# A change to a kernel

A Trainium2 kernel in raw Bass. Each change is traced through the code before it is run; then its result is given, and at the end why.

## The inputs

From the reference program:

~~~python
kernel_name = 'mk_decoder_postln_d1_seqx_r4_c9a954'
~~~

The reference program's inputs, by name, type and shape:

~~~text
x: float32 [32, 128, 512]
ctx_2048: float32 [32, 128, 512]
L0_attn_in_proj_w: float32 [2192, 512]
L0_attn_conv_w: float32 [1152, 4]
L0_attn_conv_b: float32 [1152]
L0_attn_dt_bias: float32 [16]
L0_attn_A_log: float32 [16]
L0_attn_D: float32 [16]
L0_attn_norm_w: float32 [1024]
L0_attn_out_proj_w: float32 [512, 1024]
L0_xattn_Wq: float32 [512, 512]
L0_xattn_bq: float32 [512]
L0_xattn_Wk: float32 [512, 512]
L0_xattn_bk: float32 [512]
L0_xattn_Wv: float32 [512, 512]
L0_xattn_bv: float32 [512]
L0_xattn_Wo: float32 [512, 512]
L0_xattn_bo: float32 [512]
L0_ffn_w_gate: float32 [2048, 512]
L0_ffn_w_up: float32 [2048, 512]
L0_ffn_w_down: float32 [512, 2048]
~~~

## The kernel

This version passes the check below. Parts that the changes do not touch are left out, as marked.

~~~python
from contextlib import ExitStack
import concourse.bass as bass
from concourse import mybir
ALU = mybir.AluOpType
ACT = mybir.ActivationFunctionType
F32 = mybir.dt.float32
F32R = mybir.dt.float32r
BF16 = mybir.dt.bfloat16
AX_X = mybir.AxisListType.X
P = 128
SEQ = 128
GROUP = 4
D = 512
KD = D // P
COLS = GROUP * SEQ
E = 2 * D
HS, PS, NS = 16, 64, 64
ME = E // P
TAPS = 4
# ... lines 20 to 23 left out
LN_EPS, RMS_EPS, Q_EPS = 1e-5, 1e-6, 1e-5
class Chain:
    def __init__(self, eng, sem, per_group):
        self.eng, self.sem, self.per_group, self.g, self.n = eng, sem, per_group, 0, 0
    def group(self, g):
        self.g, self.n = g, 0
    def then_wait(self, instruction):
        instruction.then_inc(self.sem, 1)
        self.n += 1
        self.eng.wait_ge(self.sem, self.g * self.per_group + self.n)
    def end(self):
        assert self.n == self.per_group, (self.n, self.per_group)
def norm_stats(dve, chain, scrap, r, stats, mean_var):
    chain.then_wait(dve.bn_stats(stats, r))
    dve.memset(scrap, 0.0)
    chain.then_wait(dve.bn_aggr(mean_var, stats))
    return dve.tensor_scalar(mean_var[:, 1:2], mean_var[:, 1:2], LN_EPS, None, ALU.add)
def split(act, low, hi, lo, src, hi_done, lo_done, n):
    if act is not None:
        act.activation(hi, src, ACT.Copy).then_inc(hi_done, 1)
    if low is not None:
        low.wait_ge(hi_done, n)
        low.tensor_tensor(lo, src, hi.bitcast(F32), ALU.subtract).then_inc(lo_done, 1)
def matmul3(pe, out, lhs, rhs, start, stop):
    pe.matmul(out, lhs[0], rhs[0], start=start, stop=False)
    pe.matmul(out, lhs[0], rhs[1], start=False, stop=False)
    return pe.matmul(out, lhs[1], rhs[0], start=False, stop=stop)
def mamba_phase(nc, x, x_t, w_in_t, conv_w, conv_b, dt_bias, a_log, d_skip, norm_w, w_out_t, x1):
    n_groups = x.shape[0] // COLS
    GATE0, H0, B0, DT0 = 0, E, 2 * E, 2 * E + 2 * NS
# ... lines 54 to 65 stand in the diff
        def sb(name, shape, dt=F32):
            return ctx.enter_context(nc.sbuf_tensor(name, shape, dt))
        def ps(name, shape):
            return ctx.enter_context(nc.psum_tensor(name, shape, F32))
        def sem(name):
            return ctx.enter_context(nc.semaphore(name))
        w_in = [sb(n, [P, KD, PROJ], F32R) for n in ("w_in_hi", "w_in_lo")]
        w_out = sb("w_out", [P, ME, D])
        cw_h, cb_h = sb("cw_h", [P, ME, TAPS]), sb("cb_h", [P, ME])
# ... lines 75 to 110 stand in the diff
        w_hi_done, w_lo_done = sem("w_hi_done"), sem("w_lo_done")
        loaded_xt, loaded_xg = sem("loaded_xt"), [sem(f"loaded_xg{b}") for b in range(2)]
        x_hi_done, x_lo_done = sem("x_hi_done"), sem("x_lo_done")
        masks_set, a_ready0, w_out_scaled = sem("masks_set"), sem("a_ready0"), sem("w_out_scaled")
        halved = sem("halved")
        filled = {k: sem(f"{k}_filled") for k in per_group}
        z_done, bc_taps_done, h_taps_done, gate_done, g_m_done, hdt_done, ss_done, resid_done = (
            sem(n) for n in ("z_done", "bc_taps_done", "h_taps_done", "gate_done", "g_m_done", "hdt_done", "ss_done",
                             "resid_done"))
        read = {"dt": z_done, "bc": bc_taps_done, "h": h_taps_done, "gate": gate_done, "cb": g_m_done, "turn": hdt_done,
# ... lines 121 to 128 stand in the diff
        mt_done = sem("mt_done")
# ... lines 130 to 149 stand in the diff
        def groups(eng, parts):
            for what in FOR_NEXT:
                if what in parts:
                    parts[what](1, 0)
            def body(g, last):
                for what, j in ORDER:
                    if what in FOR_NEXT:
                        if what in parts and not last:
                            parts[what](g + 1, j)
                    elif what in parts:
                        parts[what](g, j)
# ... lines 161 to 167 stand in the diff
            for i, (lo, hi, src) in enumerate(w_parts):
                if act is not None:
                    act.wait_ge(loaded_w[i], 16)
                for k in range(KD):
                    split(act, low, w_in[0][:, k, lo:hi], w_in[1][:, k, lo:hi], src[:, k], w_hi_done, w_lo_done, i * KD + k + 1)
        block = ctx.enter_context(nc.Block())
        @block.sync
        def _(sp):
            for semaphore, share in shares:
                sp.sem_inc(semaphore, share)
            w_view = w_in_t.rearrange("(k p) n -> p k n", p=P)
            xt_view = x_t.rearrange("(k p) t -> p k t", p=P)
            for i, (lo, hi, dst) in enumerate(w_parts):
                sp.dma_start(dst, w_view[:, :, lo:hi]).then_inc(loaded_w[i], 16)
                if i == 0:
                    sp.dma_start(xt_raw[:], xt_view[:, :, 0:COLS]).then_inc(loaded_xt, 16)
            sp.dma_start(w_out[:], w_out_t.rearrange("(m p) n -> p m n", p=P)).then_inc(loaded_w[3], 16)
            x_view = x.rearrange("(n p) d -> p n d", p=P)
# ... lines 186 to 205 stand in the diff
                body(g, False)
            body(n_groups, True)
            for b in range(2):
                sp.wait_ge(x1_stored[b], (n_groups + 1) * GROUP // 2 * 16)
        @block.gpsimd
# ... lines 211 to 221 stand in the diff
            pool.affine_select(out=ident[:], in_=ident[:], compare_op=ALU.not_equal, fill=1.0, base=0,
                               pattern=[[-1, P]], channel_multiplier=1).then_inc(masks_set, 1)
            pool.wait_ge(masks_set, 5)
# ... lines 225 to 256 stand in the diff
                     (neg_a[:], a_log.partition_broadcast(P)),
                     (cw_bc[:], conv_w[E:E + 2 * NS, :].rearrange("(c p) k -> p c k", p=NS)),
                     (cb_bc[:], conv_b[E:E + 2 * NS].rearrange("(c p) -> p c", p=NS)),
                     (cw_h[:], conv_w[0:E, :].rearrange("(m p) k -> p m k", p=P)),
                     (cb_h[:], conv_b[0:E].rearrange("(m p) -> p m", p=P)),
                     (norm_col[:], norm_w.rearrange("(m p) -> p m", p=P)))
            with nc.allow_non_contiguous_dma(reason="small per-channel constants"):
                for dst, src in small:
                    act.dma_start(dst, src).then_inc(loaded_small, 16)
                for half in range(2):
                    act.dma_start(d_col[half * PS:(half + 1) * PS, :],
                                  d_skip.rearrange("(m a) -> a m", a=2)[half].partition_broadcast(PS)).then_inc(loaded_small, 16)
            act.wait_ge(loaded_small, 16 * (len(small) + 2))
            act.activation(neg_a[:], neg_a[:], ACT.Exp).then_inc(a_ready0, 1)
            def x_high(g, _):
                act.wait_ge(loaded_xt, g * 16 + 16)
                act.wait_ge(filled["gate"], g * ME)
                for k in range(KD):
# ... lines 275 to 282 stand in the diff
                wait_filled(act, g, "bc", 0)
                act.wait_ge(filled["cb"], g * GROUP)
                for i in range(2):
                    act.activation(bc_t[:, i], bank_of[("bc", 0)][i * NS:(i + 1) * NS, :], ACT.Identity, bias=cb_bc[:, i:i + 1],
                                   scale=cw_bc[:, i, TAPS - 1:TAPS]).then_inc(bc_tap, 1)
                act.wait_ge(h_ready, g * ME)
                for i in range(2):
                    act.wait_ge(bc_taps_done, g * 2 + i + 1)
                    act.activation(tanh[0:NS, i], bc_t[:, i], ACT.Tanh).then_inc(bc_tanh, 1)
            def h_tanh_of(g, m):
                act.wait_ge(h_taps_done, g * ME + m + 1)
                act.wait_ge(h_ready, g * ME + m - 1)
                act.activation(tanh[:, m % 2], h_t[:, m], ACT.Tanh).then_inc(h_tanh, 1)
            def h(g, m):
                if m == 0:
                    act.wait_ge(w_lo_done, 2 * KD)
                    act.wait_ge(bc_ready, g * 2 + 2)
                    for half in range(2):
                        act.wait_ge(y_read[half], g * GROUP)
                wait_filled(act, g, "h", m)
                act.activation(h_t[:, m], bank_of[("h", m)][:], ACT.Identity, bias=cb_h[:, m:m + 1],
                               scale=cw_h[:, m, TAPS - 1:TAPS]).then_inc(h_tap, 1)
                if m:
# ... lines 306 to 327 stand in the diff
                at, body = uses.index((kind, n)) - 4, g
                if kind in FOR_NEXT and isinstance(g, int) and g == 1:
# ... lines 330 to 336 stand in the diff
                    for kind_next, m in uses:
                        if kind_next in FOR_NEXT and bank_of[(kind_next, m)] is bank_of[(kind, n)] and (kind_next, m) != uses[at]:
                            pe.wait_ge(read[kind_next], (g + 1) * (2 if kind_next == "bc" else 1))
                what, i = uses[at]
                share = 2 if what == "bc" else per_group[what]
                of = body + 1 if what in FOR_NEXT else body
                pe.wait_ge(read[what], of * share + (2 if what == "bc" else i + 1))
                return bank_of[(kind, n)]
            def project(g, kind, n, lo):
                bank = fill(g, is_last(g) and kind not in FOR_NEXT, kind, n)
# ... lines 347 to 352 left out
            def time_steps(g, _):
                if isinstance(g, int) and g == 1:
                    pe.wait_ge(w_lo_done, KD)
                pe.wait_ge(x_lo_done, g * KD + KD)
                bank = fill(g, False, "dt", 0)
                for j in range(GROUP):
                    for k in range(KD):
                        mm = matmul3(pe, bank[:, j * HS:(j + 1) * HS], [t[:, k, j * SEQ:(j + 1) * SEQ] for t in xt],
                                     [w[:, k, DT0:PROJ] for w in w_in], k == 0, k == KD - 1)
                mm.then_inc(filled["dt"], 1)
            def bc(g, _):
                project(g, "bc", 0, B0)
            def h(g, m):
                if m == 0:
                    pe.wait_ge(w_lo_done, 2 * KD)
                project(g, "h", m, H0 + m * P)
            def gate(g, m):
# ... lines 370 to 381 stand in the diff
                pe.matmul(bank[:, 0:SEQ], bc_t[:, 0, t], bc_t[:, 1, t], start=True, stop=True).then_inc(filled["cb"], 1)
            def turn(g, j):
                if j == 0:
                    pe.wait_ge(h_ready, g * ME + ME)
                for half in range(2):
                    bank = fill(g, is_last(g), "turn", 2 * j + half)
                    for i in range(ME // 2):
                        mm = pe.transpose(bank[:, i * P:(i + 1) * P], h_t[:, half * ME // 2 + i, j * SEQ:(j + 1) * SEQ], ident[:])
                    mm.then_inc(filled["turn"], 1)
            def recur(g, j):
                pe.wait_ge(hdt_done, (g * GROUP + j + 1) * 2)
                for half in range(2):
                    pe.wait_ge(y_read[half], g * GROUP + j)
                    for i in range(ME // 2):
                        for odd in range(2):
                            n = (half * ME // 2 + i) * 2 + odd
                            if n % QH == 0:
                                pe.wait_ge(mt_done, (g * GROUP + j) * NQ + n // QH + 1)
# ... lines 400 to 411 stand in the diff
                for m in range(ME):
# ... lines 413 to 419 stand in the diff
            def bc16(t):
                return t.unsqueeze(1).to_broadcast([P, GROUP, HS])
            def time_steps(g, _):
                own_dt.group(g)
# ... lines 424 to 443 stand in the diff
                for shift in range(1, TAPS):
                    o = out[:, :, shift:]
                    ins = dve.scalar_tensor_tensor(o, src[:, :, 0:SEQ - shift], w[:, TAPS - 1 - shift:TAPS - shift], o,
                                                   ALU.mult, ALU.add)
                    if shift < TAPS - 1:
                        chain.then_wait(ins)
                return ins
            def silu(out, t, ready):
                dve.scalar_tensor_tensor(out, t, 1.0, out, ALU.add, ALU.mult).then_inc(ready, 1)
            def bc(g, _):
                own_bc.group(g)
                for i in range(2):
                    dve.wait_ge(bc_tap, g * 2 + i + 1)
                    taps(own_bc, bc_t[:, i], bank_of[("bc", 0)][i * NS:(i + 1) * NS, :], cw_bc[:, i]).then_inc(bc_taps_done, 1)
                for i in range(2):
                    dve.wait_ge(bc_tanh, g * 2 + i + 1)
                    silu(bc_t[:, i], tanh[0:NS, i], bc_ready)
                own_bc.end()
            def h_silu(g, m):
                dve.wait_ge(h_tanh, g * ME + m + 1)
                silu(h_t[:, m], tanh[:, m % 2], h_ready)
            def h(g, m):
                if m == 0:
                    own.group(g)
                dve.wait_ge(h_tap, g * ME + m + 1)
                taps(own, h_t[:, m], bank_of[("h", m)][:], cw_h[:, m]).then_inc(h_taps_done, 1)
# ... lines 470 to 481 stand in the diff
            def turn(g, j):
                dve.wait_ge(y_filled1[j % 2], g * 2 + j // 2)
                for half in range(2):
                    wait_filled(dve, g, "turn", 2 * j + half)
                    hh = slice(half * HS // 2, (half + 1) * HS // 2)
                    dve.tensor_tensor(hdt[:, j % 2, hh, :], bank_of[("turn", 2 * j + half)][:].rearrange("p (h c) -> p h c", c=PS),
                                      dt[:, j, hh].unsqueeze(2).to_broadcast([P, HS // 2, PS]), ALU.mult).then_inc(hdt_done, 1)
            def decays(g, j):
                dve.wait_ge(g_m_done, g * GROUP + j + 1)
                for q in range(NQ):
                    dve.wait_ge(exp_done[q], g * GROUP + j + 1)
                    dve.tensor_tensor(decay[:, j % 2, q], decay[:, j % 2, q],
# ... lines 494 to 499 stand in the diff
                        dve.wait_ge(y_filled1[j % 2], g * 2 + j // 2 + 1)
                    elif i == 0:
                        dve.wait_ge(y_filled0, g * GROUP + j + 1)
                    ins = dve.scalar_tensor_tensor(y_t[:, j % 2, m, :], h_t[:, m, j * SEQ:(j + 1) * SEQ],
# ... lines 504 to 523 stand in the diff
            dve.wait_ge(loaded_small, 16 * 9)
            dve.wait_ge(a_ready0, 1)
            for t in (cw_h, cb_h, cw_bc, cb_bc, norm_col):
                dve.tensor_scalar(t[:], t[:], 0.5, None, ALU.mult).then_inc(halved, 1)
            dve.tensor_scalar(neg_a[:], neg_a[:], -1.0, None, ALU.mult).then_inc(halved, 1)
            dve.wait_ge(halved, 6)
            split_weights(None, dve)
            dve.wait_ge(loaded_w[3], 16)
# ... lines 532 to 539 stand in the diff
    NB = SEQ // TB
    BQ = NB // 4
    RB = 16 * HA
    OUTSIDE = -1e30
    ctx = ExitStack()
    with ctx:
        def sb(name, shape, dt=F32):
            return ctx.enter_context(nc.sbuf_tensor(name, shape, dt))
        def ps(name, shape):
            return ctx.enter_context(nc.psum_tensor(name, shape, F32))
        def sem(name):
            return ctx.enter_context(nc.semaphore(name))
        w = {k: sb(f"w_{k}", [P, KD, D]) for k in "kvqo"}
        bias = {k: sb(f"b_{k}", [P, KD]) for k in "kvq"}
        bo_bc = sb("bo_bc", [P, D])
        identb, pair_mask = sb("identb", [P, P]), sb("pair_mask", [P, TB, HA])
        own_half = sb("own_half", [P, TB])
        minus_half_b, scrap = sb("minus_half_b", [P, 1]), sb("scrap_b", [P, 1])
# ... lines 558 to 570 left out
        stats, mean_var, rstd = sb("stats_b", [P, 6]), sb("mean_var_b", [P, 2, 2]), sb("rstd_b", [P, 2, 1])
# ... lines 572 to 582 left out
        scores_done, masked, shifted, exped, inv_done, normed, turned, v_turned, pv_done, pv_read = (
            sem(n) for n in ("scores_done", "masked", "shifted", "exped", "inv_done", "normed", "turned", "v_turned",
                             "pv_done", "pv_read"))
        xres_ready, resid_done, var_done, rstd_done, x2_done, dve_own = (
# ... lines 587 to 590 left out
        shares = [(t, 4) for t in (*filled.values(), *evac.values(), masked, shifted, exped, inv_done, normed, turned,
# ... lines 592 to 596 left out
        def groups(eng, step):
            step(1, True, False)
            with eng.Fori(2, n_groups + 1) as g:
                step(g, True, True)
            step(n_groups + 1, False, True)
        @block.sync
        def _(sp):
            for semaphore, share in shares:
                sp.sem_inc(semaphore, share)
            for k, view in (("k", wk_t), ("v", wv_t), ("q", wq_t), ("o", wo_t)):
                sp.dma_start(w[k][:], view.rearrange("(k p) n -> p k n", p=P)).then_inc(loaded, 16)
            with nc.allow_non_contiguous_dma(reason="small per-channel constants"):
                for k, view in (("k", bk), ("v", bv), ("q", bq)):
                    sp.dma_start(bias[k][:], view.rearrange("(m p) -> p m", p=P)).then_inc(loaded, 16)
                sp.dma_start(bo_bc[:], bo.partition_broadcast(P)).then_inc(loaded, 16)
            def step(g, now, before):
                def regroup(k, src):
                    sp.wait_ge(evac[k], g * 4 + 4)
                    for i in range(GROUP):
                        for j in range(GROUP):
                            to, of = slice(j * DA, (j + 1) * DA), slice(i * DA, (i + 1) * DA)
                            if k == "q":
                                dst, part = heads[k][to].rearrange("d a h b -> d (a h) b")[:, i::4, :], q_parts[of, j]
                            else:
                                dst, part = heads[k][to, i::4, :], src[of, :, j * SEQ:(j + 1) * SEQ]
                            sp.dma_start(dst, part).then_inc(regrouped[k], 16)
                if now:
                    sp.wait_ge(scores_done, g)
                    regroup("k", proj[0])
                    sp.wait_ge(v_turned, g)
                    regroup("v", proj[1])
                if before:
                    sp.wait_ge(pv_read, (g - 1) * 4 + 4)
                    sp.wait_ge(filled["o"], (g - 1) * 4)
# ... lines 631 to 636 left out
                if before:
                    for j in range(GROUP):
                        sp.wait_ge(x2_done, (g - 1) * GROUP + j + 1)
# ... lines 640 to 642 left out
            for b in range(2):
                sp.wait_ge(x2_stored[b], (n_groups + 1) * 32)
        @block.gpsimd
        def _(pool):
# ... lines 647 to 651 left out
            def step(g, now, before):
                if now:
                    pool.wait_ge(filled["v"], g * 4)
                    pool.dma_start(ctxt[:], ctx_t.rearrange("(k p) t -> p k t", p=P)[:, :, bass.ds((g - 1) * COLS, COLS)]).then_inc(loaded_ctx, 16)
                    pool.wait_ge(filled["t"], g * 4)
                    pool.dma_start(x1g[:], x1.rearrange("(n p) d -> p n d", p=P)[:, bass.ds((g - 1) * GROUP, GROUP), :]).then_inc(loaded_x1, 16)
                if before:
                    p = g - 1
                    pool.wait_ge(resid_done, p * 4)
                    pool.dma_start(xres[:], x1.rearrange("(n p) d -> p n d", p=P)[:, bass.ds((p - 1) * GROUP, GROUP), :]).then_inc(loaded_xres, 16)
                    for r in range(4):
                        b = slice(r * BQ, (r + 1) * BQ)
                        pool.wait_ge(inv_done, p * 4 + r + 1)
                        pool.tensor_tensor(prob[:, b], prob[:, b], inv[:, b].unsqueeze(2).to_broadcast([P, BQ, HA * TB]),
                                           ALU.mult).then_inc(normed, 1)
                    pool.wait_ge(loaded, 16 * 8)
                    pool.wait_ge(loaded_xres, p * 16)
                    pool.tensor_tensor(xres[:], xres[:], bo_bc[:].unsqueeze(1).to_broadcast([P, GROUP, D]),
                                       ALU.add).then_inc(xres_ready, 1)
                    for j in range(GROUP):
                        pool.wait_ge(var_done, p * GROUP + j + 1)
                        pool.tensor_tensor(rstd[:, j % 2], mean_var[:, j % 2, 1:2], minus_half_b[:], ALU.pow).then_inc(rstd_done, 1)
# ... lines 674 to 676 left out
        def _(act):
            act.wait_ge(loaded, 16 * 8)
            def step(g, now, before):
# ... lines 680 to 689 left out
                if before:
                    for r in range(4):
                        b = slice(r * BQ, (r + 1) * BQ)
                        act.wait_ge(shifted, (g - 1) * 4 + r + 1)
                        act.activation(prob[:, b], prob[:, b], ACT.Exp).then_inc(exped, 1)
                if now:
# ... lines 696 to 701 left out
                    for k in range(KD):
                        act.wait_ge(filled["t"], g * 4 + k + 1)
                        act.activation(x1_t[:, k], work[k][:], ACT.Copy).then_inc(evac["t"], 1)
                if before:
                    act.wait_ge(regrouped["a"], (g - 1) * RB)
                    act.wait_ge(pv_done, (g - 1) + 1)
                    for r in range(4):
                        act.activation(attn[:].rearrange("p h (a b) -> p b a h", a=TB)[:, r * BQ:(r + 1) * BQ],
                                       pair[r][:].rearrange("p b (a h) -> p b a h", a=TB), ACT.Copy).then_inc(pv_read, 1)
# ... lines 711 to 716 left out
        def _(pe):
# ... lines 718 to 778 left out
        def _(dve):
# ... lines 780 to 786 left out
            def step(g, now, before):
# ... lines 788 to 815 left out
                if before:
                    def norm(j):
# ... lines 818 to 833 left out
def ffn_phase(nc, x2, wg_t, wu_t, wd_t, out):
# ... lines 835 to 838 left out
    with ctx:
        def sb(name, shape, dt=F32):
            return ctx.enter_context(nc.sbuf_tensor(name, shape, dt))
        def ps(name, shape):
            return ctx.enter_context(nc.psum_tensor(name, shape, F32))
        def sem(name):
            return ctx.enter_context(nc.semaphore(name))
# ... lines 846 to 853 left out
        identc, minus_half_c, scrap = sb("identc", [P, P]), sb("minus_half_c", [P, 1]), sb("scrap_c", [P, 1])
# ... lines 855 to 859 left out
        gate = sb("gate", [P, 2, 512])
# ... lines 861 to 863 left out
        stats, mean_var, rstd = sb("stats_c", [P, 6]), sb("mean_var_c", [P, 2, 2]), sb("rstd_c", [P, 2, 1])
# ... lines 865 to 877 left out
        resid_done, var_done, rstd_done, out_done, dve_own = (
            sem(n) for n in ("resid_done_c", "var_done_c", "rstd_done_c", "out_done", "dve_own_c"))
        out_stored = [sem(f"out_stored{b}") for b in range(2)]
        DVE_X, DVE_U, DVE_R = 3, 6, 2
        x_own, u_own, r_own = sem("x_own"), sem("u_own"), sem("r_own")
        T = GROUP
        shares = [(t, T) for t in (xv_done, xturn_filled, xq_done, sx_done, v_done, down_filled, resid_done, var_done,
# ... lines 885 to 899 left out
        def _(sp):
# ... lines 901 to 911 left out
        def _(pool):
# ... lines 913 to 931 left out
        def _(act):
# ... lines 933 to 968 left out
        def _(pe):
# ... lines 970 to 1012 left out
        def _(dve):
# ... lines 1014 to 1026 left out
            def quantise_x(n, g, j):
                own = Chain(dve, x_own, DVE_X)
# ... lines 1029 to 1039 left out
            def quantise_h(n, j):
                own = Chain(dve, u_own, DVE_U)
# ... lines 1042 to 1054 left out
            def residual(n, j):
                own = Chain(dve, r_own, DVE_R)
# ... lines 1057 to 1063 left out
            def norm(n, g, j):
# ... lines 1065 to 1122 left out
~~~

## The check

Each version is built for the chip and then run in the instruction-level simulator with its race detector on. The run must end, and the outputs must be finite and agree with the reference within bounds. A version can fail by a data race, a semaphore race, a deadlock, NaN or inf, wrong values, a read of memory that it has not written, or a refusal by the build. The simulator fills memory that was never written with NaN and refuses most reads of bytes that still belong to an earlier tile.

## Change 1, to the kernel above

~~~diff
--- before.py
+++ after.py
@@ -54,12 +54,14 @@
     PROJ = DT0 + HS
     QH = 4
     NQ = HS // QH
-    ORDER = [("h", m) for m in range(7)] + [
-        ("seg", 0), ("h", 7), ("gate", 0), ("turn", 0), ("gate", 1), ("mt", 0), ("gate", 2), ("seg", 1), ("turn", 1),
-        ("gate", 3), ("y", 0), ("mt", 1), ("gate", 4), ("gate", 5), ("seg", 2), ("turn", 2), ("gate", 6), ("y", 1),
-        ("mt", 2), ("gate", 7), ("gy", 0), ("x", 0), ("sq", 0), ("seg", 3), ("turn", 3), ("gy", 1), ("y", 2), ("sq", 1),
-        ("mt", 3), ("out", 0), ("dt", 0), ("gy", 2), ("out", 1), ("norm", 0), ("sq", 2), ("bc", 0), ("y", 3), ("gy", 3),
-        ("out", 2), ("norm", 1), ("sq", 3), ("out", 3), ("norm", 2), ("norm", 3)]
+    ORDER = [("h", 0), ("h", 1), ("h", 2), ("h", 3), ("gate", 0), ("h", 4), ("seg", 0), ("h", 5), ("gate", 1), ("seg", 1),
+             ("h", 6), ("h", 7), ("mt", 0), ("silu", 0), ("gate", 2), ("none", 0), ("seg", 2), ("gate", 3), ("turn", 0), ("seg", 3),
+             ("gate", 4), ("y", 0), ("skip", 0), ("mt", 1), ("turn", 1), ("seg", 4), ("gate", 5), ("gy", 0), ("seg", 5),
+             ("y", 1), ("skip", 1), ("mt", 2), ("gate", 6), ("gy", 2), ("turn", 2), ("seg", 6), ("gate", 7), ("gy", 1),
+             ("gy", 3), ("seg", 7), ("mt", 3), ("turn", 3), ("y", 2), ("sq", 0), ("x", 0), ("out", 0), ("ss", 0),
+             ("skip", 2), ("gy", 4), ("gy", 5), ("resid", 0), ("sq", 1), ("out", 1), ("ss", 1), ("norm", 0), ("y", 3),
+             ("skip", 3), ("gy", 6), ("gy", 7), ("resid", 1), ("sq", 2), ("dt", 0), ("bc", 0), ("norm", 1), ("out", 2),
+             ("ss", 2), ("resid", 2), ("sq", 3), ("norm", 2), ("out", 3), ("ss", 3), ("resid", 3), ("norm", 3)]
     FOR_NEXT = ("x", "dt", "bc")
     ctx = ExitStack()
     with ctx:
@@ -75,36 +77,39 @@
         cw_bc, cb_bc = sb("cw_bc", [NS, 2, TAPS]), sb("cb_bc", [NS, 2])
         bias_dt, neg_a = sb("bias_dt", [P, HS]), sb("neg_a", [P, HS])
         d_col, norm_col = sb("d_col", [P, ME]), sb("norm_col", [P, ME])
-        later = sb("later", [P, SEQ])
+        later = sb("later", [P, SEQ], F32R)
         upto = sb("upto", [P, SEQ])
-        ones = sb("ones", [P, 1])
         ident = sb("ident", [P, P])
+        columns = sb("columns", [P, 3])
+        ones, scrap, minus_half = (columns[:, i:i + 1] for i in range(3))
         xt_raw = sb("xt_raw", [P, KD, COLS])
         xt = [sb(n, [P, KD, COLS], F32R) for n in ("xt_hi", "xt_lo")]
-        xg = sb("xg", [P, 2, D])
+        xr = sb("xr", [P, 2, D])
         h_t = sb("h_t", [P, ME, COLS])
         bc_t = sb("bc_t", [NS, 2, COLS])
         gate_t = sb("gate_t", [P, ME, COLS])
         tanh = sb("tanh", [P, 2, COLS])
-        z, z_abs, z_exp, z_u = (sb(n, [P, GROUP, HS]) for n in ("z", "z_abs", "z_exp", "z_u"))
-        z_ln, z_c, dt, a = (sb(n, [P, GROUP, HS]) for n in ("z_ln", "z_c", "dt", "a"))
-        masked_a = sb("masked_a", [P, NQ, QH, SEQ])
+        z, dt, z_u = (sb(n, [P, GROUP, HS]) for n in ("z", "dt", "z_u"))
+        a, z_exp, z_ln, a_hi = z, dt, z_u, z_u
+        masked_a = [sb(n, [P, NQ, QH, SEQ], F32R) for n in ("masked_a_hi", "masked_a_lo")]
         g_m = sb("g_m", [P, SEQ])
         decay = sb("decay", [P, 2, NQ, QH, SEQ])
         hdt = sb("hdt", [P, 2, HS, PS])
         y_t = sb("y_t", [P, 2, ME, SEQ])
         y_sq = sb("y_sq", [P, ME, SEQ])
         rms = sb("rms", [P, 2])
-        r1 = sb("r1", [P, 2, D])
         stats, mean_var, rstd = sb("stats", [P, 6]), sb("mean_var", [P, 2, 2]), sb("rstd", [P, 2, 1])
-        scrap, minus_half = sb("scrap", [P, 1]), sb("minus_half", [P, 1])
         work = [ps(f"work{b}", [P, COLS]) for b in range(4)]
         seg = [ps(f"seg{b}", [P, QH, SEQ]) for b in range(2)]
         y_ps = [ps(f"y_ps{b}", [P, ME // 2, SEQ]) for b in range(2)]
         uses = []
         for what, j in ORDER:
-            uses += {"h": [("h", j)], "gate": [("gate", j)], "seg": [("cb", j)], "turn": [("turn", 2 * j), ("turn", 2 * j + 1)],
-                     "out": [("ss", j), ("out", j)], "dt": [("dt", 0)], "bc": [("bc", 0)]}.get(what, [])
+            if what in ("h", "gate", "out", "ss", "dt", "bc"):
+                uses += [(what, j)]
+            elif what in ("turn", "none"):
+                uses += [(what, 2 * j), (what, 2 * j + 1)]
+            elif what == "seg" and j % 2:
+                uses += [("cb", j // 2)]
         bank_of = {u: work[n % 4] for n, u in enumerate(uses)}
         per_group = {"dt": 1, "bc": 1, "h": ME, "gate": ME, "cb": GROUP, "turn": 2 * GROUP, "ss": GROUP, "out": GROUP}
         loaded_w, loaded_small = [sem(f"loaded_w{i}") for i in range(4)], sem("loaded_small")
@@ -121,8 +126,9 @@
                 "ss": ss_done, "out": resid_done}
         bc_tap, h_tap, bc_tanh, h_tanh, bc_ready, h_ready, gate_tanh = (
             sem(n) for n in ("bc_tap", "h_tap", "bc_tanh", "h_tanh", "bc_ready", "h_ready", "gate_tanh"))
-        z_abs_done, z_exp_done, z_u_done, z_ln_done, a_done = (
-            sem(n) for n in ("z_abs_done", "z_exp_done", "z_u_done", "z_ln_done", "a_done"))
+        z_abs_done, z_exp_done, z_u_done, z_c_done, z_ln_done, a_done = (
+            sem(n) for n in ("z_abs_done", "z_exp_done", "z_u_done", "z_c_done", "z_ln_done", "a_done"))
+        later_set = sem("later_set")
         masked_a_done = [sem(f"masked_a_done{q}") for q in range(NQ)]
         seg_done = [sem(f"seg_done{q}") for q in range(NQ)]
         exp_done = [sem(f"exp_done{q}") for q in range(NQ)]
@@ -130,20 +136,21 @@
         y_filled0 = sem("y_filled0")
         y_filled1 = [sem(f"y_filled1_{b}") for b in range(2)]
         y_read = [sem(f"y_read{b}") for b in range(2)]
-        yf_done, sq_done, x1_done = (sem(n) for n in ("yf_done", "sq_done", "x1_done"))
+        yf_done = [sem(f"yf_done{b}") for b in range(2)]
+        sq_done, x1_done = sem("sq_done"), sem("x1_done")
         rms_done, var_done, rstd_done = (sem(n) for n in ("rms_done", "var_done", "rstd_done"))
         x1_stored = [sem(f"x1_stored{b}") for b in range(2)]
         dve_own, dt_own, pool_step = sem("dve_own"), sem("dt_own"), sem("pool_step")
-        TAP_STEPS, OUT_STEPS, DT_STEPS = TAPS - 2, 2, 3
+        TAP_STEPS, OUT_STEPS, DT_STEPS = TAPS - 2, 2, 4
         OWN_STEPS = TAP_STEPS * ME + OUT_STEPS * GROUP
         bc_own = sem("bc_own")
         shares = [(filled[k], n) for k, n in per_group.items()]
         shares += [(read[k], 2 if k == "bc" else n) for k, n in per_group.items()]
-        shares += [(t, 1) for t in (z_abs_done, z_exp_done, z_u_done, z_ln_done, a_done)]
+        shares += [(t, 1) for t in (z_abs_done, z_exp_done, z_u_done, z_c_done, z_ln_done, a_done)]
         shares += [(t, 2) for t in (bc_tap, bc_tanh, bc_ready, *y_filled1)] + [(t, ME) for t in (h_tap, h_tanh, h_ready, gate_tanh)]
         shares += [(mt_done, GROUP * NQ), (dve_own, OWN_STEPS), (dt_own, DT_STEPS), (bc_own, 2 * TAP_STEPS)]
-        shares += [(t, GROUP) for t in (*masked_a_done, *seg_done, *exp_done, y_filled0, *y_read, yf_done, sq_done,
-                                        x1_done, rms_done, var_done, rstd_done)]
+        shares += [(t, GROUP) for t in (*seg_done, *exp_done, y_filled0, *y_read, *yf_done, sq_done, x1_done,
+                                        rms_done, var_done, rstd_done)] + [(t, 2 * GROUP) for t in masked_a_done]
         shares += [(t, 32) for t in (*x1_stored, *loaded_xg)] + [(t, KD) for t in (x_hi_done, x_lo_done)] + [(loaded_xt, 16)]
         def wait_filled(eng, g, kind, n):
             eng.wait_ge(filled[kind], g * per_group[kind] + n + 1)
@@ -161,7 +168,7 @@
             with eng.Fori(1, n_groups) as g:
                 body(g, False)
             body(n_groups, True)
-        w_parts = ((B0, PROJ, masked_a[:].rearrange("p q h s -> p (q h s)")[:, 0:KD * (PROJ - B0)].rearrange("p (k n) -> p k n", k=KD)),
+        w_parts = ((B0, PROJ, decay[:].rearrange("p j q h s -> p (j q h s)")[:, 0:KD * (PROJ - B0)].rearrange("p (k n) -> p k n", k=KD)),
                    (H0, B0, h_t[:].rearrange("p m t -> p (m t)").rearrange("p (k n) -> p k n", k=KD)),
                    (GATE0, H0, gate_t[:].rearrange("p m t -> p (m t)").rearrange("p (k n) -> p k n", k=KD)))
         def split_weights(act, low):
@@ -186,20 +193,20 @@
             x1_view = x1.rearrange("(n p) d -> p n d", p=P)
             def body(g, last):
                 def residual(j):
-                    sp.wait_ge(resid_done, g * GROUP + j - 1)
-                    sp.dma_start(xg[:, j % 2:j % 2 + 1, :], x_view[:, bass.ds((g - 1) * GROUP + j, 1), :]).then_inc(loaded_xg[j % 2], 16)
+                    sp.wait_ge(x1_stored[j % 2], (g * 2 + j // 2) * 16)
+                    sp.dma_start(xr[:, j % 2:j % 2 + 1, :], x_view[:, bass.ds((g - 1) * GROUP + j, 1), :]).then_inc(loaded_xg[j % 2], 16)
                 def store(j):
                     sp.wait_ge(x1_done, g * GROUP + j + 1)
-                    sp.dma_start(x1_view[:, bass.ds((g - 1) * GROUP + j, 1), :], r1[:, j % 2:j % 2 + 1, :]).then_inc(x1_stored[j % 2], 16)
+                    sp.dma_start(x1_view[:, bass.ds((g - 1) * GROUP + j, 1), :], xr[:, j % 2:j % 2 + 1, :]).then_inc(x1_stored[j % 2], 16)
                 residual(0)
                 residual(1)
                 if not last:
                     sp.wait_ge(x_lo_done, g * KD + KD)
                     sp.dma_start(xt_raw[:], xt_view[:, :, bass.ds(g * COLS, COLS)]).then_inc(loaded_xt, 16)
+                store(0)
                 residual(2)
-                store(0)
+                store(1)
                 residual(3)
-                store(1)
                 store(2)
                 store(3)
             with sp.Fori(1, n_groups) as g:
@@ -211,11 +218,11 @@
         def _(pool):
             pool.memset(ones[:], 1.0).then_inc(masks_set, 1)
             pool.memset(minus_half[:], -0.5).then_inc(masks_set, 1)
-            pool.memset(later[:], 1.0).then_inc(pool_step, 1)
+            pool.memset(g_m[:], 1.0).then_inc(pool_step, 1)
             pool.memset(upto[:], 1.0).then_inc(pool_step, 1)
             pool.memset(ident[:], 0.0).then_inc(pool_step, 1)
             pool.wait_ge(pool_step, 3)
-            pool.affine_select(out=later[:], in_=later[:], compare_op=ALU.is_gt, fill=0.0, base=0,
+            pool.affine_select(out=g_m[:], in_=g_m[:], compare_op=ALU.is_gt, fill=0.0, base=0,
                                pattern=[[-1, SEQ]], channel_multiplier=1).then_inc(masks_set, 1)
             pool.affine_select(out=upto[:], in_=upto[:], compare_op=ALU.is_ge, fill=0.0, base=0,
                                pattern=[[1, SEQ]], channel_multiplier=-1).then_inc(masks_set, 1)
@@ -225,32 +232,35 @@
             def x_low(g, _):
                 for k in range(KD):
                     split(None, pool, xt[0][:, k], xt[1][:, k], xt_raw[:, k], x_hi_done, x_lo_done, g * KD + k + 1)
-            def mask_a(g, j):
-                for q in range(NQ):
+            def mask_a(g, j, half):
+                for q in (2 * half, 2 * half + 1):
                     pool.wait_ge(seg_done[q], g * GROUP + j)
-                    pool.tensor_tensor(
-                        masked_a[:, q], upto[:].unsqueeze(1).to_broadcast([P, QH, SEQ]),
-                        a[:, j, q * QH:(q + 1) * QH].unsqueeze(2).to_broadcast([P, QH, SEQ]),
-                        ALU.mult).then_inc(masked_a_done[q], 1)
+                    for masked, part in zip(masked_a, (a_hi, a)):
+                        pool.tensor_tensor(
+                            masked[:, q], upto[:].unsqueeze(1).to_broadcast([P, QH, SEQ]),
+                            part[:, j, q * QH:(q + 1) * QH].unsqueeze(2).to_broadcast([P, QH, SEQ]),
+                            ALU.mult).then_inc(masked_a_done[q], 1)
             def first_mask(g, _):
-                pool.wait_ge(w_lo_done, KD)
                 pool.wait_ge(a_done, g + 1)
-                mask_a(g, 0)
-            def next_mask(g, j):
-                if j + 1 < GROUP:
-                    mask_a(g, j + 1)
-            def gate_y(g, j):
                 for half in range(2):
-                    pool.wait_ge(y_read[half], g * GROUP + j + 1)
-                pool.wait_ge(gate_done, g * ME + ME)
-                pool.tensor_tensor(y_t[:, j % 2], y_t[:, j % 2], gate_t[:, :, j * SEQ:(j + 1) * SEQ],
-                                   ALU.mult).then_inc(yf_done, 1)
-            def powers(g, j):
+                    mask_a(g, 0, half)
+            def next_mask(g, n):
+                if n // 2 + 1 < GROUP:
+                    mask_a(g, n // 2 + 1, n % 2)
+            def gate_y(g, n):
+                j, half = n // 2, n % 2
+                m = slice(half * ME // 2, (half + 1) * ME // 2)
+                pool.wait_ge(y_read[half], g * GROUP + j + 1)
+                pool.wait_ge(gate_done, g * ME + (half + 1) * ME // 2)
+                pool.tensor_tensor(y_t[:, j % 2, m], y_t[:, j % 2, m], gate_t[:, m, j * SEQ:(j + 1) * SEQ],
+                                   ALU.mult).then_inc(yf_done[half], 1)
+            def rms_power(g, j):
                 pool.wait_ge(ss_done, g * GROUP + j + 1)
                 pool.tensor_tensor(rms[:, 1:2], rms[:, 0:1], minus_half[:], ALU.pow).then_inc(rms_done, 1)
+            def rstd_power(g, j):
                 pool.wait_ge(var_done, g * GROUP + j + 1)
                 pool.tensor_tensor(rstd[:, j % 2], mean_var[:, j % 2, 1:2], minus_half[:], ALU.pow).then_inc(rstd_done, 1)
-            groups(pool, {"x": x_low, "dt": first_mask, "seg": next_mask, "gy": gate_y, "out": powers})
+            groups(pool, {"x": x_low, "dt": first_mask, "seg": next_mask, "gy": gate_y, "ss": rms_power, "resid": rstd_power})
         @block.scalar
         def _(act):
             small = ((bias_dt[:], dt_bias.partition_broadcast(P)),
@@ -275,8 +285,8 @@
                     split(act, None, xt[0][:, k], None, xt_raw[:, k], x_hi_done, None, None)
             def softplus(g, _):
                 act.wait_ge(z_abs_done, g + 1)
-                act.activation(z_exp[:], z_abs[:], ACT.Exp, scale=-1.0).then_inc(z_exp_done, 1)
-                act.wait_ge(z_u_done, g + 1)
+                act.activation(z_exp[:], z_exp[:], ACT.Exp, scale=-1.0).then_inc(z_exp_done, 1)
+                act.wait_ge(z_c_done, g + 1)
                 act.activation(z_ln[:], z_u[:], ACT.Ln).then_inc(z_ln_done, 1)
             def bc(g, _):
                 act.wait_ge(halved, 4)
@@ -306,22 +316,27 @@
                     h_tanh_of(g, m - 1)
             def gate(g, m):
                 if m == 0:
-                    h_tanh_of(g, ME - 1)
                     act.wait_ge(w_lo_done, 3 * KD)
-                    act.wait_ge(yf_done, g * GROUP)
+                    for half in range(2):
+                        act.wait_ge(yf_done[half], g * GROUP)
                 wait_filled(act, g, "gate", m)
                 act.activation(gate_t[:, m, :], bank_of[("gate", m)][:], ACT.Tanh, scale=0.5).then_inc(gate_tanh, 1)
-            def exps(g, j):
-                for q in range(NQ):
+            def exps(g, n):
+                j = n // 2
+                for q in (n % 2 * 2, n % 2 * 2 + 1):
                     act.wait_ge(seg_done[q], g * GROUP + j + 1)
                     act.wait_ge(y_filled1[j % 2], g * 2 + j // 2)
                     act.activation(decay[:, j % 2, q], seg[q % 2][:], ACT.Exp).then_inc(exp_done[q], 1)
             def square(g, j):
-                act.wait_ge(yf_done, g * GROUP + j + 1)
+                for half in range(2):
+                    act.wait_ge(yf_done[half], g * GROUP + j + 1)
                 act.wait_ge(filled["ss"], g * GROUP + j)
                 act.activation(y_sq[:], y_t[:, j % 2], ACT.Square).then_inc(sq_done, 1)
+            act.wait_ge(masks_set, 5)
+            act.activation(later[:], g_m[:], ACT.Copy).then_inc(later_set, 1)
             split_weights(act, None)
-            groups(act, {"x": x_high, "dt": softplus, "bc": bc, "h": h, "gate": gate, "seg": exps, "sq": square})
+            groups(act, {"x": x_high, "dt": softplus, "bc": bc, "h": h, "silu": lambda g, _: h_tanh_of(g, ME - 1),
+                         "gate": gate, "seg": exps, "sq": square})
         @block.tensor
         def _(pe):
             def fill(g, last, kind, n):
@@ -330,7 +345,7 @@
                     return bank_of[(kind, n)]
                 if kind in FOR_NEXT:
                     body = g - 1
-                while last and at >= 0 and uses[at][0] in FOR_NEXT:
+                while at >= 0 and (uses[at][0] == "none" or last and uses[at][0] in FOR_NEXT):
                     at -= 4
                 if at < 0:
                     at, body = max(n for n in range(len(uses)) if n % 4 == at % 4), body - 1
@@ -370,12 +385,16 @@
                 if m == 0:
                     pe.wait_ge(w_lo_done, 3 * KD)
                 project(g, "gate", m, GATE0 + m * P)
-            def segments(g, j):
+            def segments(g, n):
+                j = n // 2
                 t = slice(j * SEQ, (j + 1) * SEQ)
-                for q in range(NQ):
-                    pe.wait_ge(masked_a_done[q], g * GROUP + j + 1)
+                for q in (n % 2 * 2, n % 2 * 2 + 1):
+                    pe.wait_ge(masked_a_done[q], (g * GROUP + j + 1) * 2)
                     pe.wait_ge(exp_done[(q + 2) % NQ], g * GROUP + j + (q >= 2))
-                    pe.matmul(seg[q % 2][:], later[:], masked_a[:, q], start=True, stop=True).then_inc(seg_done[q], 1)
+                    pe.matmul(seg[q % 2][:], later[:], masked_a[0][:, q], start=True, stop=False)
+                    pe.matmul(seg[q % 2][:], later[:], masked_a[1][:, q], start=False, stop=True).then_inc(seg_done[q], 1)
+                if n % 2 == 0:
+                    return
                 if j == 0:
                     pe.wait_ge(bc_ready, g * 2 + 2)
                 bank = fill(g, is_last(g), "cb", j)
@@ -400,12 +419,15 @@
                             mm = pe.matmul(y_ps[half][odd * PS:(odd + 1) * PS, i, :], hdt[:, j % 2, n, :],
                                            decay[:, j % 2, n // QH, n % QH, :], start=True, stop=True)
                     mm.then_inc(y_filled1[j % 2] if half else y_filled0, 1)
-            def output(g, j):
+            def square_sum(g, j):
                 pe.wait_ge(sq_done, g * GROUP + j + 1)
                 bank = fill(g, is_last(g), "ss", j)
                 for m in range(ME):
                     mm = pe.matmul(bank[:, 0:1], y_sq[:, m, :], ones[:], start=(m == 0), stop=(m == ME - 1))
                 mm.then_inc(filled["ss"], 1)
+            def output(g, j):
+                for half in range(2):
+                    pe.wait_ge(yf_done[half], g * GROUP + j + 1)
                 if j == 0:
                     pe.wait_ge(w_out_scaled, ME)
                 bank = fill(g, is_last(g), "out", j)
@@ -413,7 +435,8 @@
                     mm = pe.matmul(bank[:], y_t[:, j % 2, m, :], w_out[:, m, :], start=(m == 0), stop=(m == ME - 1))
                 mm.then_inc(filled["out"], 1)
             pe.wait_ge(masks_set, 5)
-            groups(pe, {"dt": time_steps, "bc": bc, "h": h, "gate": gate, "seg": segments, "turn": turn, "y": recur, "out": output})
+            pe.wait_ge(later_set, 1)
+            groups(pe, {"ss": square_sum, "dt": time_steps, "bc": bc, "h": h, "gate": gate, "seg": segments, "turn": turn, "y": recur, "out": output})
         @block.vector
         def _(dve):
             own, own_dt, own_bc = Chain(dve, dve_own, OWN_STEPS), Chain(dve, dt_own, DT_STEPS), Chain(dve, bc_own, 2 * TAP_STEPS)
@@ -424,20 +447,23 @@
                 b = bank_of[("dt", 0)]
                 dve.wait_ge(hdt_done, g * 2 * GROUP)
                 for q in range(NQ):
-                    dve.wait_ge(masked_a_done[q], g * GROUP)
+                    dve.wait_ge(masked_a_done[q], g * GROUP * 2)
                 wait_filled(dve, g, "dt", 0)
                 dve.tensor_tensor(z[:], b[:, 0:GROUP * HS].rearrange("p (j h) -> p j h", h=HS), bc16(bias_dt[:]),
                                   ALU.add).then_inc(z_done, 1)
                 dve.wait_ge(z_done, g + 1)
-                dve.scalar_tensor_tensor(z_abs[:], z[:], -1.0, z[:], ALU.mult, ALU.max).then_inc(z_abs_done, 1)
+                dve.scalar_tensor_tensor(dt[:], z[:], -1.0, z[:], ALU.mult, ALU.max).then_inc(z_abs_done, 1)
                 dve.wait_ge(z_exp_done, g + 1)
                 dve.tensor_scalar(z_u[:], z_exp[:], 1.0, None, ALU.add).then_inc(z_u_done, 1)
                 dve.wait_ge(z_u_done, g + 1)
-                own_dt.then_wait(dve.scalar_tensor_tensor(z_c[:], z_u[:], -1.0, z_exp[:], ALU.add, ALU.subtract))
-                own_dt.then_wait(dve.scalar_tensor_tensor(z_c[:], z[:], 0.0, z_c[:], ALU.max, ALU.subtract))
+                dve.scalar_tensor_tensor(dt[:], z_u[:], -1.0, z_exp[:], ALU.add, ALU.subtract).then_inc(z_c_done, 1)
+                dve.wait_ge(z_c_done, g + 1)
+                own_dt.then_wait(dve.scalar_tensor_tensor(dt[:], z[:], 0.0, dt[:], ALU.max, ALU.subtract))
                 dve.wait_ge(z_ln_done, g + 1)
-                own_dt.then_wait(dve.tensor_tensor(dt[:], z_c[:], z_ln[:], ALU.add))
-                dve.tensor_tensor(a[:], dt[:], bc16(neg_a[:]), ALU.mult).then_inc(a_done, 1)
+                own_dt.then_wait(dve.tensor_tensor(dt[:], dt[:], z_ln[:], ALU.add))
+                own_dt.then_wait(dve.tensor_tensor(a[:], dt[:], bc16(neg_a[:]), ALU.mult))
+                own_dt.then_wait(dve.tensor_scalar(a_hi[:].bitcast(F32R), a[:], 1.0, None, ALU.mult))
+                dve.tensor_tensor(a[:], a[:], a_hi[:], ALU.subtract).then_inc(a_done, 1)
                 own_dt.end()
             def taps(chain, out, src, w):
                 out, src = (t.rearrange("p (j t) -> p j t", t=SEQ) for t in (out, src))
@@ -470,12 +496,13 @@
                 if m:
                     h_silu(g, m - 1)
             def gate(g, m):
-                if m == 0:
-                    h_silu(g, ME - 1)
                 dve.wait_ge(gate_tanh, g * ME + m + 1)
                 dve.scalar_tensor_tensor(gate_t[:, m], gate_t[:, m], 1.0, bank_of[("gate", m)][:], ALU.add,
                                          ALU.mult).then_inc(gate_done, 1)
-            def c_dot_b(g, j):
+            def c_dot_b(g, n):
+                if n % 2 == 0:
+                    return
+                j = n // 2
                 dve.wait_ge(mt_done, (g * GROUP + j) * NQ)
                 wait_filled(dve, g, "cb", j)
                 dve.tensor_tensor(g_m[:], bank_of[("cb", j)][:, 0:SEQ], upto[:], ALU.mult).then_inc(g_m_done, 1)
@@ -494,6 +521,7 @@
                                       g_m[:].unsqueeze(1).to_broadcast([P, QH, SEQ]), ALU.mult).then_inc(mt_done, 1)
             def add_skip(g, j):
                 dve.wait_ge(filled["out"], g * GROUP + j - 1)
+                dve.wait_ge(sq_done, g * GROUP + j - 1)
                 for m in range(ME):
                     half, i = m // (ME // 2), m % (ME // 2)
                     if i == 0 and half:
@@ -504,20 +532,21 @@
                                                    d_col[:, m:m + 1], y_ps[half][:, i, :], ALU.mult, ALU.add)
                     if i == ME // 2 - 1:
                         ins.then_inc(y_read[half], 1)
+            def mean_square(g, j):
+                wait_filled(dve, g, "ss", j)
+                dve.wait_ge(resid_done, g * GROUP + j)
+                dve.tensor_scalar(rms[:, 0:1], bank_of[("ss", j)][:, 0:1], 0.25 / E, RMS_EPS, ALU.mult, ALU.add).then_inc(ss_done, 1)
             def residual(g, j):
-                wait_filled(dve, g, "ss", j)
-                dve.tensor_scalar(rms[:, 0:1], bank_of[("ss", j)][:, 0:1], 0.25 / E, RMS_EPS, ALU.mult, ALU.add).then_inc(ss_done, 1)
                 dve.wait_ge(rms_done, g * GROUP + j + 1)
-                dve.wait_ge(x1_stored[j % 2], (g * 2 + j // 2) * 16)
                 dve.wait_ge(loaded_xg[j % 2], (g * 2 + j // 2 + 1) * 16)
                 wait_filled(dve, g, "out", j)
-                dve.scalar_tensor_tensor(r1[:, j % 2], bank_of[("out", j)][:], rms[:, 1:2], xg[:, j % 2, :], ALU.mult,
+                dve.scalar_tensor_tensor(xr[:, j % 2], bank_of[("out", j)][:], rms[:, 1:2], xr[:, j % 2, :], ALU.mult,
                                          ALU.add).then_inc(resid_done, 1)
                 dve.wait_ge(resid_done, g * GROUP + j + 1)
-                norm_stats(dve, own, scrap[:], r1[:, j % 2], stats[:], mean_var[:, j % 2]).then_inc(var_done, 1)
+                norm_stats(dve, own, scrap[:], xr[:, j % 2], stats[:], mean_var[:, j % 2]).then_inc(var_done, 1)
             def norm(g, j):
                 dve.wait_ge(rstd_done, g * GROUP + j + 1)
-                dve.tensor_scalar(r1[:, j % 2], r1[:, j % 2], mean_var[:, j % 2, 0:1], rstd[:, j % 2],
+                dve.tensor_scalar(xr[:, j % 2], xr[:, j % 2], mean_var[:, j % 2, 0:1], rstd[:, j % 2],
                                   ALU.subtract, ALU.mult).then_inc(x1_done, 1)
                 if j == GROUP - 1:
                     own.end()
@@ -532,8 +561,8 @@
             for m in range(ME):
                 dve.tensor_scalar(w_out[:, m, :], w_out[:, m, :], norm_col[:, m:m + 1], None, ALU.mult).then_inc(w_out_scaled, 1)
             dve.wait_ge(masks_set, 5)
-            groups(dve, {"dt": time_steps, "bc": bc, "h": h, "gate": gate, "seg": c_dot_b, "turn": turn, "mt": decays,
-                         "y": add_skip, "out": residual, "norm": norm})
+            groups(dve, {"dt": time_steps, "bc": bc, "h": h, "silu": lambda g, _: h_silu(g, ME - 1), "gate": gate, "seg": c_dot_b, "turn": turn, "mt": decays,
+                         "skip": add_skip, "ss": mean_square, "resid": residual, "norm": norm})
 def attention_phase(nc, x1, ctx_t, wq_t, bq, wk_t, bk, wv_t, bv, wo_t, bo, x2):
     n_groups = x1.shape[0] // COLS
     TB = 2
~~~

### Trace

1. The hunks in order.
   - `ORDER` is rewritten: finer `seg` and `gy`, new steps `silu`, `none`, `skip`, `ss`, `resid`.
   - `later` becomes F32R. `columns` holds ones, scrap and minus_half. `xr` replaces `xg` and `r1`. `a,z_exp,z_ln,a_hi` alias `z,dt,z_u,z_u`. `masked_a` is a hi/lo pair. `uses` is rebuilt.
   - `z_c_done`, `later_set` and the `yf_done` pair are added. DT_STEPS becomes 4 and the masked_a_done share 2*GROUP.
   - Weight staging moves to `decay`.
   - SP reorders residual and store. Pool builds the mask in `g_m` and splits mask, gate and power steps. ACT gets a half-wise `exps` and copies `later`. PE skips `none`, runs two matmuls per segment and splits ss from out. DVE changes softplus, adds a sq_done wait and splits the residual.

2. Space per partition. PROJ=2192, so w_in is 70144, and w_out 16384 gives 86528. Small parameters 392: 86920. Masks, ident and columns 1548: 88468. xt_raw and xt 24576: 113044. xr 4096: 117140. h_t, bc_t, gate_t and tanh 40960: 158100. z, dt and z_u 768: 158868. masked_a 16384: 175252. g_m 512: 175764. decay 16384: 192148. hdt, y_t and y_sq 20480: 212628. The rest 56: 212684. The Trainium skill's SBUF page gives about 208 KiB usable. That is about 150 bytes spare. Rounding each to 32 bytes adds 116 and still fits; 64-byte rounding would not. The printed lines do not show the rounding, so this stays a residual risk.

3. Uses by index: 0-3 h0..h3, 4 gate0, 5 h4, 6 h5, 7 gate1, 8 cb0, 9 h6, 10 h7, 11 gate2, 12-13 none, 14 gate3, 15-16 turn0,1, 17 cb1, 18 gate4, 19-20 turn2,3, 21 gate5, 22 cb2, 23 gate6, 24-25 turn4,5, 26 gate7, 27 cb3, 28-29 turn6,7, 30 out0, 31 ss0, 32 out1, 33 ss1, 34 dt, 35 bc, 36 out2, 37 ss2, 38 out3, 39 ss3. That is forty, divisible by four.

4. Does `none` crash `per_group[what]` or lose a wait? turn1 (16) starts at 12, skips to cb0 and waits g_m_done. cb1 (17) skips 13 to h6. Wraparound lands on 36..39, never `none`. In the last body, 38 skips dt to out0 and 39 skips bc to ss0. h2 and h3 of group 1 follow the prologue's dt and bc in banks 2 and 3; the printed loop waits `read[kind_next]`.

5. Can PE wait on something DVE does later? DVE order is h0-3, gate0, h4, h5, gate1, cb0, h6, h7, mt0, silu, gate2, gate3, turn0, cb1, gate4, skip0, mt1, turn1, gate5, cb2, skip1, mt2, gate6, turn2, gate7, cb3, mt3, turn3, ss0, skip2, resid0. PE turn0 needs h_ready of all eight, and `silu` comes before it. PE y0 needs mt0 and turn0. PE cb3 needs gate6. PE y2 needs skip1 and turn2. out1 needs turn6, dt needs resid0, out2 needs resid1, out3 needs dt's z_done. Each lies earlier in DVE's list, so no cycle appears.

6. ACT and Pool order. PE seg2 needs the j=1 half 0 mask from Pool seg0; seg6 needs Pool seg4; seg7 needs Pool seg5, which follows gy0. gy0 needs skip0 and `gate_done` g*8+4, that is gate3, both earlier. gy2 before gy1 touches different halves, and each yf_done counts its own half. ACT exps n=4 waits for y0 and n=6 for y1, already issued. ACT sq3 follows bc and needs ss2; PE ss2 needs sq2 and resid1. DVE norm0 precedes resid2, which waits for the second load. All progress.

7. Segment semaphores. Each q receives two increments per step; PE waits `(g * GROUP + j + 1) * 2`, DVE waits `g * GROUP * 2`, and the share is 8. For g=1, j=0 the wait is 10, the share plus both halves. seg_done rides on the second matmul; matmuls complete in order, so both masked buffers are free. PE q=2 overwrites seg[0] only after exp_done[0] for this j.

8. Do the softplus aliases overwrite a live value? z waits for all masks (a, a_hi) and dt for all hdt. |z| goes to dt, and Exp is in place. z_u=dt+1, then z_u_done. dt=(z_u-1)-dt, then z_c_done. Only then does ACT run Ln over z_u, so DVE's read is past. max uses z before `a` overwrites it. a_hi overwrites z_ln after the add is waited. a becomes the low part after a_hi is waited. Chained waits: max, add, a, a_hi, four, matching DT_STEPS. The final a_done covers both parts. hi plus lo keeps the cumulative sums accurate, and `later` is exact 0/1.

9. `g_m` as the mask builder: memset, pool_step, affine_select, masks_set 5, ACT copy, later_set, PE wait. DVE overwrites g_m only after filled["cb"], from PE past later_set. The five masks_set increments are intact.

10. Staging in `decay`: 4*144=576 of 4096 words. Its first overwrite, exps, needs seg_done, which needs masks, a_done, filled dt and PE's `w_lo_done, KD`. Dropping Pool's w_lo_done wait is thereby covered. gate_t still waits 3*KD on ACT, now sooner, and both splitting engines finish before their groups.

11. `xr`: load 2 waits x1_stored[0] at (2g+1)*16, met only by store 0. Store 0 waits x1_done, after norm0. DVE's resid2 waits for load 2. Load 3 follows store 1. No two DMAs share one of these semaphores in flight, the hazard the Trainium skill's DMA page describes. Removing DVE's x1_stored wait leaves the order through loaded_xg.

12. y_t and rms. skip2 overwrites y_t[0]; readers are out0 (`filled["out"]` g*4+1) and Square (`sq_done` g*4+1), both waited. Out no longer follows sq, and the added sq_done wait covers Square directly. mean_square waits resid_done before reusing rms. The own chain still counts 16+8=24. h_t's next write waits y_read of both halves, and gate_t's waits both yf_done.

13. Operand rules: each segment matmul takes an F32R pair and 512 columns; Pool touches only SBUF; DVE and ACT write F32R in SBUF as `split` does. The columns of `columns` are disjoint bytes, so the scrap memset does not meet `ones`.

14. Forecast: no fault was followed to an end. The riskiest new access is Ln writing z_u in place, closed by `act.wait_ge(z_c_done, g + 1)`. The remaining doubt is the small SBUF margin. A pass is expected.

Verdict before the run: it passes the check (chance of passing: 84 in 100).

### Result

The version passed the check.

## Why change 1 passed

A near version failed with a data race:

~~~text
RaceCondition: Single-core race (core 0)
WRITE(y_t) without proper synchronization with prior op READ(y_t) which is Activation instruction #74, but this WRITE is only synchronized with Activation instructions through #71.
Prior Instruction I-663 : ACT Activation wait:S[ss_filled]>=R[Activation_tmp_517] out=[dt.float32@y_sq_set:[[1024, 128], [1, 1024]]] in=[dt.float32@y_t_set:[[2048, 128], [1, 1024]], 0, 1, 0] func=ActivationFunctionType.Square  update:S[sq_done]++1
[cut]
~~~

From that version to this one:

~~~diff
--- before.py
+++ after.py
@@ -137,5 +137,6 @@
         y_filled1 = [sem(f"y_filled1_{b}") for b in range(2)]
         y_read = [sem(f"y_read{b}") for b in range(2)]
-        yf_done, sq_done, x1_done = (sem(n) for n in ("yf_done", "sq_done", "x1_done"))
+        yf_done = [sem(f"yf_done{b}") for b in range(2)]
+        sq_done, x1_done = sem("sq_done"), sem("x1_done")
         rms_done, var_done, rstd_done = (sem(n) for n in ("rms_done", "var_done", "rstd_done"))
         x1_stored = [sem(f"x1_stored{b}") for b in range(2)]
@@ -149,6 +150,6 @@
         shares += [(t, 2) for t in (bc_tap, bc_tanh, bc_ready, *y_filled1)] + [(t, ME) for t in (h_tap, h_tanh, h_ready, gate_tanh)]
         shares += [(mt_done, GROUP * NQ), (dve_own, OWN_STEPS), (dt_own, DT_STEPS), (bc_own, 2 * TAP_STEPS)]
-        shares += [(t, GROUP) for t in (*seg_done, *exp_done, y_filled0, *y_read, sq_done, x1_done,
-                                        rms_done, var_done, rstd_done)] + [(t, 2 * GROUP) for t in (*masked_a_done, yf_done)]
+        shares += [(t, GROUP) for t in (*seg_done, *exp_done, y_filled0, *y_read, *yf_done, sq_done, x1_done,
+                                        rms_done, var_done, rstd_done)] + [(t, 2 * GROUP) for t in masked_a_done]
         shares += [(t, 32) for t in (*x1_stored, *loaded_xg)] + [(t, KD) for t in (x_hi_done, x_lo_done)] + [(loaded_xt, 16)]
         def wait_filled(eng, g, kind, n):
@@ -253,5 +254,5 @@
                 pool.wait_ge(gate_done, g * ME + (half + 1) * ME // 2)
                 pool.tensor_tensor(y_t[:, j % 2, m], y_t[:, j % 2, m], gate_t[:, m, j * SEQ:(j + 1) * SEQ],
-                                   ALU.mult).then_inc(yf_done, 1)
+                                   ALU.mult).then_inc(yf_done[half], 1)
             def rms_power(g, j):
                 pool.wait_ge(ss_done, g * GROUP + j + 1)
@@ -317,5 +318,6 @@
                 if m == 0:
                     act.wait_ge(w_lo_done, 3 * KD)
-                    act.wait_ge(yf_done, g * GROUP * 2)
+                    for half in range(2):
+                        act.wait_ge(yf_done[half], g * GROUP)
                 wait_filled(act, g, "gate", m)
                 act.activation(gate_t[:, m, :], bank_of[("gate", m)][:], ACT.Tanh, scale=0.5).then_inc(gate_tanh, 1)
@@ -327,5 +329,6 @@
                     act.activation(decay[:, j % 2, q], seg[q % 2][:], ACT.Exp).then_inc(exp_done[q], 1)
             def square(g, j):
-                act.wait_ge(yf_done, (g * GROUP + j + 1) * 2)
+                for half in range(2):
+                    act.wait_ge(yf_done[half], g * GROUP + j + 1)
                 act.wait_ge(filled["ss"], g * GROUP + j)
                 act.activation(y_sq[:], y_t[:, j % 2], ACT.Square).then_inc(sq_done, 1)
@@ -424,5 +427,6 @@
                 mm.then_inc(filled["ss"], 1)
             def output(g, j):
-                pe.wait_ge(yf_done, (g * GROUP + j + 1) * 2)
+                for half in range(2):
+                    pe.wait_ge(yf_done[half], g * GROUP + j + 1)
                 if j == 0:
                     pe.wait_ge(w_out_scaled, ME)
~~~

`ORDER` puts `("gy", 2)` before `("gy", 1)`. Since `j, half = n // 2, n % 2`, Pool gates j=1 half 0 before j=0 half 1.

The near version counted both halves on one `yf_done`. Its Square waited `(g * GROUP + j + 1) * 2`. For j=0 that is the base plus 2, which gy0 and gy2 meet together while gy1 has yet to write the upper half of `y_t[:, 0]`.

The message names the prior read as a Square with `y_t` offset 0 (an even j) and 1024 elements, so both halves. The unordered write is not named. It is likely gy1's multiply. For j=2 the count is sound, because gy4 and gy5 come after all four earlier gates. PE's `output` used the same total and carried the same weakness; the printed message does not show it.

Here `then_inc(yf_done[half], 1)` gives each half its own count. Half 0 is met in the order gy0, gy2, gy4, gy6 and half 1 in the order gy1, gy3, gy5, gy7. Both `square` and `output` wait `yf_done[half]` at `g * GROUP + j + 1` for both halves, so j=0 cannot pass without gy1.

The rule comes from the code: a counted wait identifies particular work only if increments arrive in the order it assumes. The message confirms the missing ordering.

The trace in hindsight. The forecast was right. Step 6 holds the deciding fact, "each yf_done counts its own half", but in passing: it does not work out that a joint count of 2 would be met by gy0 and gy2. Step 14 instead ranked Ln over `z_u` as the riskiest access; that one is closed by `z_c_done`, as step 8 says. Step 12 correctly closes the later overwrite of `y_t` by skip2, with both `filled["out"]` and `sq_done`. Recounted, the space total is 212684 bytes with about 150 spare; the pass settles that the build accepts it. The skips and waits of `fill` in step 4 met no fault in the simulator, which says nothing further about the chip.

To carry over. When a reordering lets one buffer's second part be produced after the next buffer's first part, check which increments can meet each consumer's total; a shared count whose total assumes the old order fails there, while one semaphore per part holds if each part's order is kept.
